# A change to a kernel

A Trainium2 kernel in raw Bass. Each change is traced through the code before it is run; then its result is given, and at the end why.

## The inputs

From the reference program:

~~~python
kernel_name = 'mk_perceiver_d1_seqx_r4_5a2f39'
~~~

The reference program's inputs, by name, type and shape:

~~~text
x: float32 [2, 256, 512]
ctx_2048: float32 [2, 4096, 512]
itok_BxS_0_1023: int32 [2, 256]
L0_xattn_W_kvc: float32 [512, 128]
L0_xattn_W_dq: float32 [512, 192]
L0_xattn_W_uq: float32 [192, 2048]
L0_xattn_W_qr: float32 [192, 1024]
L0_xattn_W_uk: float32 [128, 2048]
L0_xattn_W_kr: float32 [128, 64]
L0_xattn_W_uv: float32 [128, 2048]
L0_xattn_W_o: float32 [2048, 512]
L0_attn_Wq: float32 [512, 1024]
L0_attn_Wk: float32 [512, 512]
L0_attn_Wv: float32 [512, 512]
L0_attn_Wo: float32 [1024, 512]
L0_ffn_w_gate: float32 [1408, 512]
L0_ffn_w_up: float32 [1408, 512]
L0_ffn_w_down: float32 [512, 1408]
L0_ffn_up_reorder_index: int32 [512]
L0_ffn_down_reorder_index: int32 [1408]
~~~

## The kernel

This version passes the check below. Parts that the changes do not touch are left out, as marked.

~~~python
from contextlib import ExitStack, contextmanager
import numpy as np
import concourse.bass as bass
from concourse import mybir
F32 = mybir.dt.float32
BF16 = mybir.dt.bfloat16
I32 = mybir.dt.int32
U32 = mybir.dt.uint32
ALU = mybir.AluOpType
ACT = mybir.ActivationFunctionType
AX = mybir.AxisListType
P = 128
B, S, D = 2, 256, 512
LK = 4096
NT = B * S // P
TPB = S // P
DC = D // P
# ... lines 18 to 20 left out
WIN = LOOKBACK + 1
GQ = P // H
NG = P // GQ
GK = WIN * GQ
GN = 96
XSCALE = 1.0 / float(np.sqrt(np.float32(HD + R)))
NEG = -1e30
NH, NKV, AD = 16, 8, 64
REP = NH // NKV
SOFTCAP = 50.0
ASCALE = 256.0 ** -0.5
VW = 96
FI = 1408
FT = FI // NT
# ... lines 35 to 41 stand in the diff
        self.name, self.sem, self.step, self.n, self.base = name, sem, step, 0, 0
class Mark:
    def __init__(self, line, n, path):
        self.line, self.n, self.path = line, n, path
class Counter:
    def __init__(self, nc, es, plan):
        self.nc, self.es, self.plan = nc, es, plan
        self.new = {"K": {}, "opened": {}}
        self.lines, self.gates, self.stack, self.iters = {}, [], [], {}
        self.seen = {}
        self.eng = {"PE": nc.tensor, "ACT": nc.scalar, "DVE": nc.vector, "POOL": nc.gpsimd, "SP": nc.sync}
        self.spare = es.enter_context(nc.semaphore("s_spare"))
        for e in ("PE", "ACT", "DVE", "POOL"):
            self.line(e, 1)
    def line(self, name, step, software=False):
        assert not self.stack, "a line has to be made outside of the loops"
        ln = Line(name, self.es.enter_context(self.nc.semaphore("s_" + name)), step)
        self.lines[name] = ln
        off = 0 if software else max([k.get(name, 0) for k in self.plan["K"].values()] + [0])
        if off:
            self.nc.sync.sem_inc(ln.sem, off)
        ln.base = off
        return ln
# ... lines 65 to 67 left out
    def done(self, line, ins, *gates):
        ln = self.lines[line]
        ins.then_inc(ln.sem, ln.step)
        ln.n += ln.step
        m = Mark(ln, ln.n, self.path)
        for g in gates:
            g.opened[-1][line] = m
        return m
    def wait(self, engs, *gates):
        for e in engs.split():
            for g in gates:
                for d in range(len(g.opened) - 1, -1, -1):
                    for m in g.opened[d].values():
                        self.wait_mark(e, m)
                    if g.opened[d]:
                        break
                    if d > 0:
                        for m in self.plan["opened"].get(self.stack[d - 1][0], {}).get(g.name, {}).values():
                            self.wait_mark(e, m, prev=True)
    def wait_mark(self, eng, mark, prev=False):
        key = (eng, mark.line.name, mark.path, prev)
        if self.seen.get(key, -1) >= mark.n:
            return
        self.seen[key] = mark.n
        ln = self.lines[mark.line.name]
        v = mark.n + ln.base
        active = {x[0]: x[1] for x in self.stack}
        expr = None
        for lp in mark.path:
            k = self.plan["K"].get(lp, {}).get(mark.line.name, 0)
            if lp in active:
                if k:
                    expr = active[lp] * k if expr is None else expr + active[lp] * k
            else:
                v += (self.iters[lp] - 1) * k
# ... lines 103 to 108 stand in the diff
    @contextmanager
    def loop(self, name, n):
        if self.stack:
            self.hold(*self.eng)
        start = {k: ln.n for k, ln in self.lines.items()}
        with self.nc.Fori(0, n) as i:
            self.iters[name] = n
            self.stack.append((name, i))
            self.seen = {}
            for g in self.gates:
                g.opened.append({})
            yield i
            self.new["opened"][name] = {}
            for g in self.gates:
                inner = g.opened.pop()
                if inner:
                    self.new["opened"][name][g.name] = inner
                    g.opened[-1].update(inner)
            self.stack.pop()
            self.seen = {}
        ks = {}
        for k, ln in self.lines.items():
            d = ln.n - start.get(k, ln.n)
            ks[k] = d
            ln.n += d * (n - 1)
        self.new["K"][name] = ks
# ... lines 135 to 142 left out
        self.full, self.free = Gate(c, name + " full"), Gate(c, name + " free")
    def __getitem__(self, k):
        return self.t[k]
class Ring:
    def __init__(self, bufs):
        self.bufs, self.i, self.depth = bufs, 0, None
    def take(self):
        c = self.bufs[0].c
        if self.depth != c.path:
            self.depth, self.i = c.path, 0
        b = self.bufs[self.i % len(self.bufs)]
        self.i += 1
        return b
def build(nc, a, out, plan):
    with ExitStack() as es:
        c = Counter(nc, es, plan)
        T, A, V, G, SP = nc.tensor, nc.scalar, nc.vector, nc.gpsimd, nc.sync
        def sb(name, shape, dt=F32, scope=None):
            return Buf(c, name, (scope or es).enter_context(nc.sbuf_tensor(name, shape, dt)))
        banks = Ring([Buf(c, f"ps{i}", es.enter_context(nc.psum_tensor(f"ps{i}", [P, 512], F32))) for i in range(7)])
        psO = Buf(c, "psO", es.enter_context(nc.psum_tensor("psO", [P, 512], F32)))
        def dma_line(buf, software=False):
            ln = "d_" + buf.name
            if ln not in c.lines:
                c.line(ln, 16, software)
            return ln
        def load(buf, dst, src, eng="SP"):
            ln = dma_line(buf)
            h = c.eng[eng]
            with nc.allow_non_contiguous_dma(reason="strided weight or index layouts"):
                return c.done(ln, h.dma_start(dst, src), buf.full)
        wait, done = c.wait, c.done
        turn = [0]
        def evac(dst, dst_ap, bank, bank_ap, eng=None):
            if eng is None:
                eng = ("ACT", "DVE")[turn[0] % 2]
                turn[0] += 1
            wait(eng, bank.full)
            if eng == "ACT":
                ins = A.activation(dst_ap, bank_ap, ACT.Copy)
            else:
                ins = V.tensor_copy(dst_ap, bank_ap)
            return done(eng, ins, dst.full, bank.free)
        ident = sb("ident", [P, P])
        x1 = sb("x1", [P, NT * D])
        tab = sb("tab", [P, NT * P])
        half = sb("half", [P, 1])
        hN = sb("hN", [P, D])
        hT = sb("hT", [P, D])
        st = sb("st", [P, 12])
        wq = sb("wq", [P, DC * NH * AD])
# ... lines 194 to 200 stand in the diff
            done("DVE", V.bn_stats(st[:, 0:6], xin), st.full)
            wait("DVE", st.full)
            c.hold("DVE")
            done("DVE", V.bn_aggr(st[:, 6:8], st[:, 0:6]), st.full)
            wait("DVE", st.full)
            done("DVE", V.tensor_scalar(st[:, 8:9], st[:, 7:8], EPS, None, ALU.add), st.full)
            wait("POOL", st.full)
# ... lines 208 to 214 stand in the diff
            wait("PE", hN.full)
            wait("PE", ident.full)
            for k in range(DC):
                ins = T.transpose(ps[:, k * P:(k + 1) * P], hN[:, k * P:(k + 1) * P], ident[:])
            done("PE", ins, ps.full, hN.free)
            wait("ACT", hT.free)
            evac(hT, hT[:], ps, ps[:], "ACT")
        def matmuls(parts, *gates):
            for o, terms in parts:
                for n, (l, rh) in enumerate(terms):
                    ins = T.matmul(o, l, rh, start=n == 0, stop=n == len(terms) - 1)
            return done("PE", ins, *gates)
        def rope(ps, heads, cs, sn, ra, rb, dst, dst_ap):
# ... lines 228 to 235 left out
            done("DVE", V.tensor_tensor(av, xv, cs.unsqueeze(1).to_broadcast([P, heads, AD]), ALU.mult), ra.full)
            for d0, s0 in ((0, hf), (hf, 0)):
                m = done("DVE", V.tensor_tensor(bv[:, :, d0:d0 + hf], xv[:, :, s0:s0 + hf],
                                              sn[:, d0:d0 + hf].unsqueeze(1).to_broadcast([P, heads, hf]), ALU.mult), rb.full, ps.free)
            wait("POOL", ra.full)
            wait("POOL", rb.full)
            done("POOL", G.tensor_tensor(dst_ap.rearrange("p (h c d) -> p h c d", h=heads, c=2),
                                       av.unsqueeze(2).to_broadcast([P, heads, 2, AD]),
                                       bv.unsqueeze(2).to_broadcast([P, heads, 2, AD]), ALU.add), dst.full, ra.free, rb.free)
        with ExitStack() as xs:
# ... lines 246 to 273 left out
            done("DVE", V.tensor_copy(seg[:, 0:NT], segi[:]), seg.full)
            wait("DVE", seg.full)
            done("DVE", V.tensor_copy(seg[:, NT:NT + 1], seg[:, 0:1]), seg.full)
            wait("DVE", seg.full)
            done("DVE", V.tensor_scalar(beg[:], seg[:], -float(LOOKBACK), 0.0, ALU.add, ALU.max), beg.full)
            wait("DVE", beg.full)
            done("DVE", V.tensor_scalar(beg[:], beg[:], float(LK - WIN), None, ALU.min), beg.full)
            wait("DVE", beg.full)
            done("DVE", V.tensor_tensor(upos[:], seg[:, 0:NT], beg[:, 0:NT], ALU.subtract), upos.full)
            def gather(t):
# ... lines 284 to 286 left out
                done("DVE", V.tensor_tensor(idxc[:], beg[:, bass.ds(t, 1)], bstart[:, bass.ds(t, 1)], ALU.add), idxc.full)
                done("DVE", V.tensor_copy(idxr[:], beg[:, bass.ds(t, 1)]), idxr.full)
                for buf, idx, src in ((cg, idxc, a["ctx"].rearrange("b s d -> (b s) d")), (rt, idxr, a["ktab"])):
                    ln = dma_line(buf, software=True)
                    wait("POOL", buf.free)
# ... lines 292 to 303 left out
            wait("SP", wqr_hi.full)
# ... lines 305 to 307 left out
            wait("DVE", ident.full)
            done("DVE", V.tensor_copy(eg[:].rearrange("p (q h) -> p q h", h=H),
                                    ident[:].unsqueeze(2).to_broadcast([P, P, H])), eg.full)
            with ExitStack() as hs:
# ... lines 312 to 320 left out
                with c.loop("heads", H // HU) as hi:
                    for s in range(HU):
                        w = sets[s]
                        col = hi * (HU * HD) + s * HD
                        for k, src in (("uq_lo", a["W_uq"][0:QLO, bass.ds(col, HD)]),
# ... lines 326 to 329 left out
                            wait("SP", w[k].free)
# ... lines 331 to 341 left out
                        pg = banks.take()
                        wait("PE", pg.free)
# ... lines 344 to 347 left out
                        pv = banks.take()
                        wait("PE", pv.free)
# ... lines 350 to 352 left out
            for e in ("PE", "ACT", "DVE", "POOL", "SP"):
                for o in ("PE", "ACT", "DVE"):
                    c.wait_mark(e, Mark(c.lines[o], c.lines[o].n, ()))
# ... lines 356 to 374 left out
            for b_ in (kc, kr):
                zeroed = done("POOL", G.memset(b_[:, NG * GK:], 0.0), b_.full)
            for e in ("PE", "ACT", "DVE"):
                c.wait_mark(e, zeroed)
            def by_hq(buf, h0, n):
                return buf[:].rearrange("p (q h) -> p h q", h=H)[:, h0:h0 + n, :]
            with c.loop("tiles", NT) as ti:
                xin = x1[:, bass.ds(ti * D, D)]
# ... lines 383 to 387 left out
                done("DVE", V.tensor_scalar(mtmp[:, 0:GK], pat[:, GK:], uc, NEG, ALU.is_gt, ALU.mult), mtmp.full)
                done("DVE", V.tensor_scalar(mtmp[:, GK:], pat[:, GK:], uc, -float(LOOKBACK), ALU.subtract, ALU.is_lt), mtmp.full)
                wait("DVE", mtmp.full)
                m1 = done("DVE", V.scalar_tensor_tensor(mtmp[:, GK:], mtmp[:, GK:], NEG, mtmp[:, 0:GK], ALU.mult, ALU.add), mtmp.full)
                wait("DVE", mtmp.full)
                done("DVE", V.tensor_tensor(msk[:, 0:GK], mtmp[:, GK:], pat[:, 0:GK], ALU.add), msk.full, mtmp.free)
                wait("PE", cg.full)
                wait("ACT DVE", kc.free)
                for s in range(WIN // 3):
                    cb = ct.take()
                    wait("ACT DVE", cb.free)
                    for jj in range(3):
                        ps = banks.take()
                        wait("PE", ps.free)
                        for k in range(DC):
                            o = (3 * s + jj) * D + k * P
                            ins = T.transpose(ps[:, k * P:(k + 1) * P], cg[:, o:o + P], ident[:])
# ... lines 405 to 413 left out
                    src = ps[:, 0:3 * P].rearrange("p (j g q) -> p j g q", j=3, g=NG)
                    dst = kc[:, 0:NG * GK].rearrange("p (g j q) -> p j g q", g=NG, j=WIN)[:, 3 * s:3 * s + 3]
# ... lines 416 to 418 left out
                for s in range(WIN // 3):
                    ps = banks.take()
                    wait("PE", ps.free)
                    for jj in range(3):
                        ins = T.transpose(ps[:, jj * P:(jj + 1) * P], rt[:, (3 * s + jj) * P:(3 * s + jj + 1) * P], ident[:])
# ... lines 424 to 466 left out
                    done("DVE", V.tensor_tensor(kr[:, s * 3 * P:(s + 1) * 3 * P], ps[:, 0:3 * P],
                                              rtT[:, s * 3 * P:(s + 1) * 3 * P], ALU.mult), kr.full, ps.free, rtT.free)
                wait("ACT DVE", qr.free)
                wait("PE", qn.full)
                for n in range(4):
                    ps = banks.take()
                    wait("PE", ps.free)
                    for i in range(4):
                        ins = T.transpose(ps[:, i * P:(i + 1) * P], qn[:, (4 * n + i) * P:(4 * n + i + 1) * P], ident[:])
# ... lines 476 to 482 left out
                def scores(n):
# ... lines 484 to 491 left out
                    sv = ps[:, 0:4 * GN].rearrange("p (g k) -> p g k", g=4)[:, :, 0:GK]
                    pv = p[:].rearrange("p (g k) -> p g k", g=4)
# ... lines 494 to 496 left out
                    done("DVE", V.tensor_reduce(s[:, 0:4], sv, AX.X, ALU.max), s.full)
                    wait("DVE", s.full)
                    done("DVE", V.tensor_tensor(pv, sv, s[:, 0:4].unsqueeze(2).to_broadcast([P, 4, GK]), ALU.subtract), p.full, ps.free)
# ... lines 500 to 502 left out
                    done("DVE", V.tensor_reduce(s[:, 4:8], pv, AX.X, ALU.add), s.full)
# ... lines 504 to 507 left out
                    done("POOL", G.tensor_tensor(pv, pv, s[:, 8:12].unsqueeze(2).to_broadcast([P, 4, GK]), ALU.mult), p.full, s.free)
                    return p
                def values(n, p):
# ... lines 511 to 513 left out
                    for i in range(4):
                        ins = T.transpose(ps[0:GK, i * P:(i + 1) * P], p[:, i * GK:(i + 1) * GK], ident[:])
# ... lines 516 to 525 left out
                def key_rows(n):
                    ps = banks.take()
                    wait("PE", ps.free)
                    for i in range(4):
                        g = 4 * n + i
                        ins = T.transpose(ps[0:GK, i * P:(i + 1) * P], kc[:, g * GK:(g + 1) * GK], ident[:])
# ... lines 532 to 549 left out
                wait("PE", psO.free)
# ... lines 551 to 553 left out
                matmuls([(psO[:], [(ov[:, h, :], vo[:, h * D:(h + 1) * D]) for h in range(H)])], psO.full, oc.free)
                wait("DVE", psO.full)
                done("DVE", V.tensor_tensor(xin, psO[:], xin, ALU.add), x1.full, psO.free)
        for e in ("PE", "ACT", "DVE", "POOL", "SP"):
            for o in ("PE", "ACT", "DVE", "POOL", "d_cg", "d_rt"):
                c.wait_mark(e, Mark(c.lines[o], c.lines[o].n, ()))
        qwg = sb("qwg", [P, DC * FI], BF16)
        qwu = sb("qwu", [P, DC * FI], BF16)
        qwd = sb("qwd", [P, NFC * D], BF16)
        wsg = sb("wsg", [P, FI])
        wsu = sb("wsu", [P, FI])
# ... lines 565 to 611 stand in the diff
            wao = ssb("wao", [P, 8 * D])
            sn = ssb("sn", [P, NH * 2 * AD])
            kn2 = ssb("kn2", [P, NKV * P])
            sa, sbb = ssb("sa", [P, 512]), ssb("sbb", [P, 512])
            qT = ssb("qT", [P, NH * S])
            kT = ssb("kT", [P, NKV * S])
            v1 = ssb("v1", [P, TPB * NKV * VW])
            px = Ring([ssb(f"px{i}", [P, 3 * REP * P]) for i in range(2)])
            tri = ssb("tri", [P, P])
# ... lines 621 to 635 stand in the diff
            load(tri, tri[:], a["tri"])
            v1v = v1[:].rearrange("p (x w) -> p x w", w=VW)
            done("DVE", V.memset(v1v[:, :, AD:AD + 1], 1.0), v1.full)
            vz = done("DVE", V.memset(v1v[:, :, AD + 1:], 0.0), v1.full)
# ... lines 640 to 687 stand in the diff
                with c.loop("btiles", TPB) as t:
                    ti = b * TPB + t
                    xin = x1[:, bass.ds(ti * D, D)]
                    layer_norm(xin)
                    transpose_h()
                    wait("PE", hT.full)
                    for w in (wq, wk, wv):
                        wait("PE", w.full)
                    cos, sin = tab[:, bass.ds(ti * P, AD)], tab[:, bass.ds(ti * P + AD, AD)]
                    wait("POOL", sn.free)
                    for n in range(2):
                        ps = banks.take()
                        wait("PE", ps.free)
                        matmuls([(ps[:], [(hT[:, k * P:(k + 1) * P], wq[:, k * 1024 + n * 512:k * 1024 + (n + 1) * 512])
                                              for k in range(DC)])], ps.full, hT.free)
                        rope(ps, 8, cos, sin, sa, sbb, sn, sn[:, n * 1024:(n + 1) * 1024])
                    ps = banks.take()
                    wait("PE", ps.free)
                    matmuls([(ps[:], [(hT[:, k * P:(k + 1) * P], wk[:, k * 512:(k + 1) * 512]) for k in range(DC)])], ps.full, hT.free)
                    wait("DVE", ps.full)
                    wait("DVE", kn2.free)
                    kv = ps[:].rearrange("p (h d) -> p h d", h=NKV)
                    ko = kn2[:].rearrange("p (h d) -> p h d", h=NKV)
                    done("DVE", V.tensor_tensor(ko[:, :, 0:AD], kv, cos.unsqueeze(1).to_broadcast([P, NKV, AD]), ALU.mult), kn2.full)
                    for d0, s0 in ((0, AD // 2), (AD // 2, 0)):
                        done("DVE", V.tensor_tensor(ko[:, :, AD + d0:AD + d0 + AD // 2], kv[:, :, s0:s0 + AD // 2],
                                                  sin[:, d0:d0 + AD // 2].unsqueeze(1).to_broadcast([P, NKV, AD // 2]), ALU.mult), kn2.full, ps.free)
                    ps = banks.take()
                    wait("PE", ps.free)
                    matmuls([(ps[:], [(hT[:, k * P:(k + 1) * P], wv[:, k * 512:(k + 1) * 512]) for k in range(DC)])], ps.full, hT.free)
                    evac(v1, v1[:, bass.ds(t * (NKV * VW), NKV * VW)].rearrange("p (h w) -> p h w", w=VW)[:, :, 0:AD], ps,
                         ps[:].rearrange("p (h d) -> p h d", h=NKV), "ACT")
                    wait("PE", kn2.full)
                    for n in range(2):
                        ps = banks.take()
                        wait("PE", ps.free)
                        for i in range(4):
                            ins = T.transpose(ps[:, i * P:(i + 1) * P], kn2[:, (4 * n + i) * P:(4 * n + i + 1) * P], ident[:])
                        done("PE", ins, ps.full, kn2.free)
                        evac(kT, kT[:].rearrange("p (h s) -> p h s", s=S)[:, 4 * n:4 * n + 4, bass.ds(t * P, P)], ps,
                             ps[:].rearrange("p (h q) -> p h q", h=4))
                    wait("PE", sn.full)
                    for n in range(4):
                        ps = banks.take()
                        wait("PE", ps.free)
                        for i in range(4):
                            ins = T.transpose(ps[:, i * P:(i + 1) * P], sn[:, (4 * n + i) * P:(4 * n + i + 1) * P], ident[:])
# ... lines 735 to 741 stand in the diff
                wait("DVE", yn.free)
                def att_scores(kh):
                    q3 = qT[:, kh * REP * S:(kh + 1) * REP * S].rearrange("p (r q) -> p r q", r=REP)
                    p0 = banks.take()
                    wait("PE", p0.free)
                    matmuls([(p0[:], [(kT[:, kh * S:kh * S + P], qT[:, kh * REP * S:(kh + 1) * REP * S])])], p0.full, kT.free, qT.free)
                    p1 = banks.take()
                    wait("PE", p1.free)
                    matmuls([(p1[:, 0:REP * P], [(kT[:, kh * S + P:(kh + 1) * S], q3[:, :, P:S])])], p1.full, kT.free, qT.free)
# ... lines 751 to 753 left out
                    done("ACT", A.activation(x[:, 0:REP * S], p0[:], ACT.Tanh, scale=ASCALE / SOFTCAP), x.full, p0.free)
                    wait("ACT", p1.full)
                    done("ACT", A.activation(x[:, REP * S:], p1[:, 0:REP * P], ACT.Tanh, scale=ASCALE / SOFTCAP), x.full, p1.free)
                    wait("ACT", x.full)
                    done("ACT", A.activation(x[:], x[:], ACT.Exp, scale=SOFTCAP), x.full)
# ... lines 759 to 762 left out
                    for d in (d0, d1):
                        done("POOL", G.tensor_tensor(d, d, tri[:].unsqueeze(1).to_broadcast([P, REP, P]), ALU.mult), x.full)
                    return x
                def att_values(kh, x):
                    y = banks.take()
                    wait("PE", y.free)
                    wait("PE", x.full)
                    va, vb = v1[:, kh * VW:(kh + 1) * VW], v1[:, (NKV + kh) * VW:(NKV + kh + 1) * VW]
                    parts = [(y[:, r * VW:(r + 1) * VW], [(x[:, r * S:r * S + P], va)]) for r in range(REP)]
                    parts += [(y[:, (REP + r) * VW:(REP + r + 1) * VW],
                               [(x[:, r * S + P:(r + 1) * S], va), (x[:, REP * S + r * P:REP * S + (r + 1) * P], vb)])
                              for r in range(REP)]
                    matmuls(parts, y.full, x.free, v1.free)
                    rd = rden.take()
                    wait("DVE", y.full)
                    wait("DVE", rd.free)
                    yv = y[:, 0:2 * REP * VW].rearrange("p (t r w) -> p t r w", t=TPB, w=VW)
                    done("DVE", V.reciprocal(rd[:], y[:, AD:AD + (2 * REP - 1) * VW + 1:VW]), rd.full)
                    wait("DVE", rd.full)
# ... lines 782 to 792 stand in the diff
                    wait("ACT DVE", yT.free)
                    for n in range(2):
                        ps = banks.take()
                        wait("PE", ps.free)
                        for i in range(4):
                            o = qt * NH * AD + (4 * n + i) * P
                            ins = T.transpose(ps[:, i * P:(i + 1) * P], yn[:, o:o + P], ident[:])
                        done("PE", ins, ps.full, yn.free)
                        evac(yT, yT[:, n * 512:(n + 1) * 512], ps, ps[:])
                    wait("PE", psO.free)
                    wait("PE", yT.full)
                    matmuls([(psO[:], [(yT[:, k * P:(k + 1) * P], wao[:, k * D:(k + 1) * D]) for k in range(8)])], psO.full, yT.free)
                    xo = x1[:, bass.ds(b * (TPB * D) + qt * D, D)]
                    wait("DVE", psO.full)
                    done("DVE", V.tensor_tensor(xo, psO[:], xo, ALU.add), x1.full, psO.free)
# ... lines 808 to 895 stand in the diff
    f = np.float32
    half = R // 2
    inv = (1.0 / 10000.0 ** (np.arange(half, dtype=np.float64) / half)).astype(f)
    ang = (np.arange(LK, dtype=f)[:, None] * inv).astype(f)
    cos, sin = np.cos(ang), np.sin(ang)
    ktab = np.concatenate([cos, cos, -sin, sin], axis=1).astype(f)
    q = np.arange(P)
    own = np.where((np.arange(GK)[None, :] % GQ) == (q[:, None] % GQ), 0.0, NEG)
    place = np.broadcast_to(np.arange(GK) // GQ, (P, GK))
    tiles = np.minimum(np.arange(NT + 1), NT) % NT
    return {
        "eye": np.eye(P, dtype=f),
        "tri": np.triu(np.ones((P, P), f)),
        "ktab": ktab,
        "qtab": np.concatenate([ktab[:S]] * B, axis=0),
        "pat": np.concatenate([own, place], axis=1).astype(f),
        "bstart": np.broadcast_to((tiles // TPB * LK).astype(f), (P, NT + 1)).copy(),
    }
NAMES = {
# ... lines 915 to 918 left out
    "w_gate": "L0_ffn_w_gate", "w_up": "L0_ffn_w_up", "w_down": "L0_ffn_w_down",
    "d_idx": "L0_ffn_down_reorder_index",
}
def kernel(**inputs):
# ... lines 923 to 932 left out
    _, plan = program({"K": {}, "opened": {}})
    nc, _ = program(plan)
    r = run(nc, [arrays], core_ids=[0])
    return r.results[0]["out_0"]
~~~

## The check

Each version is built for the chip and then run in the instruction-level simulator with its race detector on. The run must end, and the outputs must be finite and agree with the reference within bounds. A version can fail by a data race, a semaphore race, a deadlock, NaN or inf, wrong values, a read of memory that it has not written, or a refusal by the build. The simulator fills memory that was never written with NaN and refuses most reads of bytes that still belong to an earlier tile.

## Change 1, to the kernel above

~~~diff
--- before.py
+++ after.py
@@ -35,7 +35,6 @@
 FCH = [(0, 128), (128, 128), (256, 96)]
 NFC = NT * len(FCH)
 FP8_MAX = 448.0
-FCOLS = [(0, 512), (512, 512), (1024, 384)]
 EPS = 1e-5
 class Line:
     def __init__(self, name, sem, step):
@@ -103,6 +102,8 @@
         if prev:
             v -= self.plan["K"].get(mark.path[-1], {}).get(mark.line.name, 0)
         self.eng[eng].wait_ge(ln.sem, v if expr is None else expr + v)
+        if eng == "SP":
+            self.hold(eng)
     def hold(self, *engs):
         for e in engs:
             self.eng[e].sem_inc(self.spare, 1)
@@ -194,7 +195,7 @@
         load(ident, ident[:], a["eye"])
         load(x1, x1[:].rearrange("p (t d) -> p t d", t=NT), a["x"].rearrange("b (t p) d -> p (b t) d", p=P))
         done("POOL", G.memset(half[:], -0.5), half.full)
-        def layer_norm(xin):
+        def layer_norm(xin, st=st, hN=hN):
             wait("DVE", x1.full)
             wait("POOL", half.full)
             wait("DVE", st.free)
@@ -208,7 +209,7 @@
             done("POOL", G.tensor_tensor(st[:, 9:10], st[:, 8:9], half[:], ALU.pow), st.full)
             wait("DVE", hN.free)
             wait("DVE", st.full)
-            m = done("DVE", V.tensor_scalar(hN[:], xin, st[:, 6:7], st[:, 9:10], ALU.subtract, ALU.mult), hN.full, st.free, x1.free)
+            done("DVE", V.tensor_scalar(hN[:], xin, st[:, 6:7], st[:, 9:10], ALU.subtract, ALU.mult), hN.full, st.free, x1.free)
         def transpose_h():
             ps = banks.take()
             wait("PE", ps.free)
@@ -565,47 +566,43 @@
         wsd = sb("wsd", [P, D])
         identb = sb("identb", [P, P], BF16)
         ones = sb("ones", [P, P])
-        yq, mq = sb("yq", [P, FI]), sb("mq", [P, FI])
-        qs = sb("qs", [P, 4])
         done("DVE", V.tensor_copy(identb[:], ident[:]), identb.full)
         done("POOL", G.memset(ones[:], 1.0), ones.full)
         zeroed = done("POOL", G.memset(qwd[:], 0.0), qwd.full)
-        def quantise(src, src_ap, n, rows, dst, dst_ap, *gates):
-            wait("DVE", src.full)
-            wait("DVE", qs.free)
-            done("DVE", V.tensor_reduce(qs[0:rows, 0:1], src_ap, AX.X, ALU.max, apply_absolute_value=True), qs.full)
-            wait("DVE", qs.full)
-            done("DVE", V.reciprocal(qs[0:rows, 1:2], qs[0:rows, 0:1]), qs.full)
-            wait("DVE", qs.full)
-            done("DVE", V.tensor_scalar(qs[0:rows, 3:4], qs[0:rows, 1:2], FP8_MAX, None, ALU.mult), qs.full)
-            done("DVE", V.tensor_scalar(qs[0:rows, 2:3], qs[0:rows, 0:1], 1.0 / FP8_MAX, None, ALU.mult), qs.full)
-            y, m = yq[0:rows, 0:n], mq[0:rows, 0:n]
-            wait("ACT", yq.free)
-            wait("DVE", mq.free)
-            wait("ACT", src.full)
-            wait("ACT", qs.full)
-            done("ACT", A.activation(y, src_ap, ACT.Copy, scale=qs[0:rows, 3:4]), yq.full, src.free, qs.free)
-            wait("DVE", yq.full)
-            done("DVE", V.tensor_scalar(m.bitcast(U32), y.bitcast(U32), 0x7F800000, 0x00400000,
-                                      ALU.bitwise_and, ALU.bitwise_or), mq.full)
-            wait("DVE", mq.full)
-            done("DVE", V.tensor_scalar(m, m, 1.5 * 2.0 ** -6, 2.0 ** 20, ALU.max, ALU.mult), mq.full)
-            wait("POOL", mq.full)
-            wait("POOL", yq.full)
-            done("POOL", G.tensor_tensor(y, y, m, ALU.add), yq.full)
-            wait("DVE", yq.full)
-            wait("DVE", dst.free)
-            return done("DVE", V.tensor_tensor(dst_ap, y, m, ALU.subtract), dst.full, yq.free, mq.free, *gates)
-        def spread(scale_ap, rows, dst, dst_ap):
-            wait("DVE", dg.free)
-            wait("DVE", ident.full)
-            done("DVE", V.tensor_scalar(dg[0:rows, 0:rows], ident[0:rows, 0:rows], scale_ap, None, ALU.mult), dg.full, qs.free)
+        def quant_scale(src, src_ap, segs, y, y_ap, s):
+            rows = src_ap.shape[0]
+            sv = src_ap.rearrange("p (s n) -> p s n", s=segs)
+            yv = y_ap.rearrange("p (s n) -> p s n", s=segs)
+            top, mul, inv, sc = (s[0:rows, i * 2:i * 2 + segs] for i in range(4))
+            wait("DVE", src.full, s.free)
+            done("DVE", V.tensor_reduce(top, sv, AX.X, ALU.max, apply_absolute_value=True), s.full)
+            wait("DVE", s.full)
+            done("DVE", V.reciprocal(inv, top), s.full)
+            wait("DVE", s.full)
+            done("DVE", V.tensor_scalar(mul, inv, FP8_MAX, None, ALU.mult), s.full)
+            scaled = done("DVE", V.tensor_scalar(sc, top, 1.0 / FP8_MAX, None, ALU.mult), s.full)
+            wait("ACT", src.full, s.full, y.free)
+            for i in range(segs):
+                done("ACT", A.activation(yv[:, i], sv[:, i], ACT.Copy, scale=mul[:, i:i + 1]), y.full, src.free, s.free)
+            return sc
+        def quant_magic(y, y_ap, m, m_ap):
+            wait("DVE", y.full, m.free)
+            done("DVE", V.tensor_scalar(m_ap.bitcast(U32), y_ap.bitcast(U32), 0x7F800000, 0x00400000,
+                                        ALU.bitwise_and, ALU.bitwise_or), m.full)
+            wait("DVE", m.full)
+            done("DVE", V.tensor_scalar(m_ap, m_ap, 1.5 * 2.0 ** -6, 2.0 ** 20, ALU.max, ALU.mult), m.full)
+            wait("POOL", m.full, y.full)
+            done("POOL", G.tensor_tensor(y_ap, y_ap, m_ap, ALU.add), y.full)
+        def quant_out(y, y_ap, m, m_ap, dst, dst_ap):
+            wait("DVE", y.full, m.full, dst.free)
+            done("DVE", V.tensor_tensor(dst_ap, y_ap, m_ap, ALU.subtract), dst.full, y.free, m.free)
+        def spread(s, scale_ap, rows, dst, dst_ap, dg):
+            wait("DVE", dg.free, s.full, ident.full)
+            done("DVE", V.tensor_scalar(dg[0:rows, 0:rows], ident[0:rows, 0:rows], scale_ap, None, ALU.mult), dg.full, s.free)
             ps = banks.take()
-            wait("PE", ps.free)
-            wait("PE", dg.full)
-            wait("PE", ones.full)
+            wait("PE", ps.free, dg.full, ones.full)
             matmuls([(ps[:, 0:rows], [(ones[0:rows, :], dg[0:rows, 0:rows])])], ps.full, dg.free)
-            evac(dst, dst_ap, ps, ps[:, 0:rows])
+            evac(dst, dst_ap, ps, ps[:, 0:rows], "ACT")
         with ExitStack() as ss:
             ssb = lambda n, s, d=F32: sb(n, s, d, ss)
             wk, wv = ssb("wk", [P, DC * NKV * AD]), ssb("wv", [P, DC * NKV * AD])
@@ -621,15 +618,18 @@
             rden = Ring([ssb(f"rden{i}", [P, 2 * REP]) for i in range(2)])
             yn = ssb("yn", [P, TPB * NH * AD])
             yT = ssb("yT", [P, NH * AD])
-            wr = Ring([ssb(f"wr{i}", [P, D]) for i in range(2)])
-            wdr = ssb("wdr", [P, FI])
-            di = Ring([ssb(f"di{i}", [P, 1], I32) for i in range(3)])
+            wr = [ssb(f"wr{i}", [P, FI]) for i in range(3)]
+            wm = [ssb(f"wm{i}", [P, FI]) for i in range(2)]
+            wsc = [ssb(f"wsc{i}", [P, 8]) for i in range(3)]
+            di = [ssb(f"di{i}", [P, 1], I32) for i in range(3)]
             wb = ssb("wb", [P, FI], BF16)
-            dg = ssb("dg", [P, P])
-            for buf in (*di.bufs, wdr):
+            dgs = Ring([ssb(f"dg{i}", [P, P]) for i in range(2)])
+            for buf in di:
                 dma_line(buf)
-            for buf in wr.bufs:
-                dma_line(buf, software=True)
+            for buf in wr:
+                c.line("g_" + buf.name, 16, software=True)
+                if buf is not wr[2]:
+                    c.line("d_" + buf.name, 16)
             load(wk, wk[:].rearrange("p (k n) -> p k n", k=DC), a["Wk"].rearrange("(k p) n -> p k n", p=P))
             load(wv, wv[:].rearrange("p (k n) -> p k n", k=DC), a["Wv"].rearrange("(k p) n -> p k n", p=P))
             load(wao, wao[:].rearrange("p (k n) -> p k n", k=8), a["Wo"].rearrange("(k p) n -> p k n", p=P))
@@ -640,48 +640,71 @@
             for e in ("PE", "ACT", "DVE"):
                 c.wait_mark(e, vz)
                 c.wait_mark(e, zeroed)
-            def quantise_weights(ti):
-                for s, (o, n) in enumerate(FCH):
-                    d = di.take()
+            NPC = TPB * (len(FCH) + 1)
+            def piece(b, p):
+                ti, s = b * TPB + p // (len(FCH) + 1), p % (len(FCH) + 1)
+                o, n = FCH[s] if s < len(FCH) else (None, P)
+                return ti, o, n, wr[p % 3], wm[p % 2], wsc[p % 3]
+            def fetch_index(b, p):
+                ti, o, n, _, _, _ = piece(b, p)
+                if o is not None:
+                    d = di[p % 3]
                     wait("SP", d.free)
                     load(d, d[0:n, :], a["d_idx"].rearrange("(n o) -> n o", o=1)[bass.ds(ti * FT + o, n), :])
-                    for src, qw, ws in ((a["w_gate"], qwg, wsg), (a["w_up"], qwu, wsu)):
-                        w = wr.take()
-                        ln = dma_line(w)
-                        wait("POOL", w.free)
-                        wait("POOL", d.full)
-                        c.hold("POOL")
-                        done(ln, G.indirect_dma_start(w[0:n, :], None, src,
-                                                      bass.IndirectOffsetOnAxis(ap=d[0:n, 0:1], axis=0)), w.full)
-                        quantise(w, w[0:n, :], D, n, wb, wb[0:n, 0:D], d.free)
-                        spread(qs[0:n, 2:3], n, ws, ws[:, bass.ds(ti * FT + o, n)])
+            def fetch(b, p):
+                ti, o, n, w, _, _ = piece(b, p)
+                if o is None:
+                    wait("SP", w.free)
+                    done("d_" + w.name, SP.dma_start(w[:], a["w_down"][bass.ds(ti * P, P), :]), w.full)
+                    return
+                d = di[p % 3]
+                wait("POOL", w.free, d.full)
+                for i, src in enumerate((a["w_gate"], a["w_up"])):
+                    c.hold("POOL")
+                    done("g_" + w.name, G.indirect_dma_start(w[0:n, i * D:(i + 1) * D], None, src,
+                                                             bass.IndirectOffsetOnAxis(ap=d[0:n, 0:1], axis=0)), w.full, d.free)
+            def piece_scale(b, p):
+                _, o, n, w, _, s = piece(b, p)
+                ap = w[:] if o is None else w[0:n, 0:2 * D]
+                quant_scale(w, ap, 1 if o is None else 2, w, ap, s)
+            def piece_magic(b, p):
+                _, o, n, w, m, _ = piece(b, p)
+                e = FI if o is None else 2 * D
+                quant_magic(w, w[0:n, 0:e], m, m[0:n, 0:e])
+            def piece_out(b, p):
+                ti, o, n, w, m, s = piece(b, p)
+                e = FI if o is None else 2 * D
+                quant_out(w, w[0:n, 0:e], m, m[0:n, 0:e], wb, wb[0:n, 0:e])
+                if o is None:
+                    spread(s, s[:, 6:7], P, wsd, wsd[:, bass.ds(ti * P, P)], dgs.take())
+                    wait("PE", wb.full, identb.full)
+                    for i in range(NT):
                         ps = banks.take()
                         wait("PE", ps.free)
-                        wait("PE", wb.full)
-                        wait("PE", identb.full)
                         pb = ps[:].bitcast(BF16)
-                        for k in range(DC):
-                            ins = T.transpose(pb[:, k * P:k * P + n], wb[0:n, k * P:(k + 1) * P], identb[0:n, 0:n])
+                        for k, (o, n) in enumerate(FCH):
+                            ins = T.transpose(pb[0:n, k * P:(k + 1) * P], wb[:, i * FT + o:i * FT + o + n], identb[:])
                         done("PE", ins, ps.full, wb.free)
-                        evac(qw, qw[:].rearrange("p (k m) -> p k m", k=DC)[:, :, bass.ds(ti * FT + o, n)], ps,
-                             pb[:, 0:DC * P].rearrange("p (k m) -> p k m", k=DC)[:, :, 0:n], "ACT")
-                wait("SP", wdr.free)
-                load(wdr, wdr[:], a["w_down"][bass.ds(ti * P, P), :])
-                quantise(wdr, wdr[:], FI, P, wb, wb[:])
-                spread(qs[:, 2:3], P, wsd, wsd[:, bass.ds(ti * P, P)])
-                for i in range(NT):
-                    ps = banks.take()
-                    wait("PE", ps.free)
-                    wait("PE", wb.full)
+                        qv = qwd[:].rearrange("p (c o) -> p c o", o=D)
+                        pv = pb[:, 0:3 * P].rearrange("p (s o) -> p s o", s=3)
+                        evac(qwd, qv[:, 3 * i:3 * i + 2, bass.ds(ti * P, P)], ps, pv[:, 0:2, :], "ACT")
+                        evac(qwd, qv[0:FCH[2][1], 3 * i + 2, bass.ds(ti * P, P)], ps, pv[0:FCH[2][1], 2, :], "ACT")
+                    return
+                for i, (qw, ws) in enumerate(((qwg, wsg), (qwu, wsu))):
+                    spread(s, s[0:n, 6 + i:7 + i], n, ws, ws[:, bass.ds(ti * FT + o, n)], dgs.take())
+                    ps = banks.take()
+                    wait("PE", ps.free, wb.full, identb.full)
                     pb = ps[:].bitcast(BF16)
-                    for s, (o, n) in enumerate(FCH):
-                        ins = T.transpose(pb[0:n, s * P:(s + 1) * P], wb[:, i * FT + o:i * FT + o + n], identb[:])
+                    for k in range(DC):
+                        ins = T.transpose(pb[:, k * P:k * P + n], wb[0:n, i * D + k * P:i * D + (k + 1) * P], identb[0:n, 0:n])
                     done("PE", ins, ps.full, wb.free)
-                    qv = qwd[:].rearrange("p (c o) -> p c o", o=D)
-                    pv = pb[:, 0:3 * P].rearrange("p (s o) -> p s o", s=3)
-                    evac(qwd, qv[:, 3 * i:3 * i + 2, bass.ds(ti * P, P)], ps, pv[:, 0:2, :], "ACT")
-                    evac(qwd, qv[0:FCH[2][1], 3 * i + 2, bass.ds(ti * P, P)], ps, pv[0:FCH[2][1], 2, :], "ACT")
+                    evac(qw, qw[:].rearrange("p (k m) -> p k m", k=DC)[:, :, bass.ds(ti * FT + o, n)], ps,
+                         pb[:, 0:DC * P].rearrange("p (k m) -> p k m", k=DC)[:, :, 0:n], "ACT")
             with c.loop("batches", B) as b:
+                for p in range(3):
+                    fetch_index(b, p)
+                fetch(b, 0)
+                fetch(b, 1)
                 wait("ACT DVE", qT.free)
                 wait("ACT DVE", kT.free)
                 wait("ACT DVE", v1.free)
@@ -735,7 +758,6 @@
                         done("PE", ins, ps.full, sn.free)
                         evac(qT, qT[:].rearrange("p (h s) -> p h s", s=S)[:, 4 * n:4 * n + 4, bass.ds(t * P, P)], ps,
                              ps[:].rearrange("p (h q) -> p h q", h=4))
-                    quantise_weights(ti)
                 wait("PE", qT.full)
                 wait("PE", kT.full)
                 wait("PE", v1.full)
@@ -782,11 +804,21 @@
                     done("DVE", V.tensor_tensor(
                         yn[:].rearrange("p (t r w) -> p t r w", t=TPB, w=AD)[:, :, kh * REP:(kh + 1) * REP, :], yv[:, :, :, 0:AD],
                         rd[:].rearrange("p (t r) -> p t r", t=TPB).unsqueeze(3).to_broadcast([P, TPB, REP, AD]), ALU.mult), yn.full, y.free, rd.free)
+                assert NPC == NKV
                 x_prev = att_scores(0)
                 for kh in range(NKV):
                     x_next = att_scores(kh + 1) if kh + 1 < NKV else None
+                    piece_scale(b, kh)
                     att_values(kh, x_prev)
+                    if kh:
+                        piece_out(b, kh - 1)
+                    piece_magic(b, kh)
+                    if kh + 2 < NPC:
+                        fetch(b, kh + 2)
+                    if kh + 3 < NPC:
+                        fetch_index(b, kh + 3)
                     x_prev = x_next
+                piece_out(b, NPC - 1)
                 wait("PE", yn.full)
                 wait("PE", wao.full)
                 for qt in range(TPB):
@@ -808,88 +840,107 @@
         for e in ("PE", "ACT", "DVE", "POOL", "SP"):
             for o in ("PE", "ACT", "DVE", "POOL"):
                 c.wait_mark(e, Mark(c.lines[o], c.lines[o].n, ()))
-        xq = sb("xq", [P, D], BF16)
-        xqT = sb("xqT", [P, D], BF16)
-        gb, ub = sb("gb", [P, FI]), sb("ub", [P, FI])
-        tq = sb("tq", [P, FI], BF16)
-        tqT = sb("tqT", [P, NFC * P], BF16)
-        sx = sb("sx", [P, 2])
-        ot = sb("ot", [P, D])
+        TU = 2
+        tiles = [dict(
+            st=sb(f"st_{u}", [P, 12]), hN=sb(f"hN_{u}", [P, D]), xq=sb(f"xq_{u}", [P, D], BF16),
+            xm=sb(f"xm_{u}", [P, D]), xs=sb(f"xs_{u}", [P, 8]), xqT=sb(f"xqT_{u}", [P, D], BF16),
+            g=[sb(f"g{i}_{u}", [P, FT]) for i in range(NT)], t=[sb(f"t{i}_{u}", [P, FT]) for i in range(NT)],
+            tops=sb(f"tops_{u}", [P, NT]), ts=sb(f"ts_{u}", [P, 4]),
+            tq=[sb(f"tq{i}_{u}", [P, FT], BF16) for i in range(NT)],
+            tqT=[sb(f"tqT{i}_{u}", [P, len(FCH) * P], BF16) for i in range(NT)],
+            ot=sb(f"ot_{u}", [P, D])) for u in range(TU)]
         c.line("d_out", 16)
-        zeroed = done("POOL", G.memset(tqT[:], 0.0), tqT.full)
+        for tile in tiles:
+            for b_ in tile["tqT"]:
+                zeroed = done("POOL", G.memset(b_[:], 0.0), b_.full)
         for e in ("ACT", "DVE"):
             c.wait_mark(e, zeroed)
         wait("DVE", x1.full)
-        with c.loop("ffn", NT) as ti:
+        def ffn(ti, w):
             xin = x1[:, bass.ds(ti * D, D)]
-            layer_norm(xin)
-            quantise(hN, hN[:], D, P, xq, xq[:])
-            wait("DVE", sx.free)
-            wait("DVE", qs.full)
-            done("DVE", V.tensor_copy(sx[:, 0:1], qs[:, 2:3]), sx.full, qs.free)
+            hN, xq, xm, xs, xqT, ts, ot = (w[k] for k in ("hN", "xq", "xm", "xs", "xqT", "ts", "ot"))
+            layer_norm(xin, w["st"], hN)
+            yield
+            quant_scale(hN, hN[:], 1, hN, hN[:], xs)
+            yield
+            quant_magic(hN, hN[:], xm, xm[:])
+            yield
+            quant_out(hN, hN[:], xm, xm[:], xq, xq[:])
             ps = banks.take()
-            wait("PE", ps.free)
-            wait("PE", xq.full)
-            wait("PE", identb.full)
+            wait("PE", ps.free, xq.full, identb.full)
             pb = ps[:].bitcast(BF16)
             for k in range(DC):
                 ins = T.transpose(pb[:, k * P:(k + 1) * P], xq[:, k * P:(k + 1) * P], identb[:])
             done("PE", ins, ps.full, xq.free)
             wait("ACT", xqT.free)
             evac(xqT, xqT[:], ps, pb[:, 0:D], "ACT")
-            wait("PE", xqT.full)
-            wait("ACT DVE", sx.full)
-            wait("ACT", gb.free)
-            wait("DVE", ub.free)
-            for o, n in FCOLS:
+            yield
+            wait("PE", xqT.full, qwg.full, qwu.full)
+            for i, (g, t) in enumerate(zip(w["g"], w["t"])):
+                o = i * FT
+                pg, pu = banks.take(), banks.take()
+                for ps, qw in ((pg, qwg), (pu, qwu)):
+                    wait("PE", ps.free)
+                    matmuls([(ps[:, 0:FT], [(xqT[:, k * P:(k + 1) * P], qw[:, k * FI + o:k * FI + o + FT]) for k in range(DC)])],
+                            ps.full, xqT.free)
+                wait("ACT", pg.full, xs.full, g.free)
+                done("ACT", A.activation(g[:], pg[:, 0:FT], ACT.Copy, scale=xs[:, 6:7]), g.full, pg.free, xs.free)
+                wait("DVE", pu.full, wsu.full, xs.full, t.free)
+                done("DVE", V.scalar_tensor_tensor(t[:], pu[:, 0:FT], xs[:, 6:7], wsu[:, o:o + FT], ALU.mult, ALU.mult),
+                     t.full, pu.free, xs.free)
+                wait("POOL", g.full, wsg.full)
+                done("POOL", G.tensor_tensor(g[:], g[:], wsg[:, o:o + FT], ALU.mult), g.full)
+            yield
+            tops = w["tops"]
+            wait("DVE", tops.free)
+            for i, (g, t) in enumerate(zip(w["g"], w["t"])):
+                wait("ACT", g.full)
+                done("ACT", A.activation(g[:], g[:], ACT.Silu), g.full)
+                wait("DVE", g.full, t.full)
+                done("DVE", V.tensor_tensor(t[:], t[:], g[:], ALU.mult), t.full, g.free)
+                wait("DVE", t.full)
+                done("DVE", V.tensor_reduce(tops[:, i:i + 1], t[:], AX.X, ALU.max, apply_absolute_value=True), tops.full)
+            yield
+            wait("DVE", tops.full, ts.free)
+            done("DVE", V.tensor_reduce(ts[:, 0:1], tops[:], AX.X, ALU.max), ts.full, tops.free)
+            wait("DVE", ts.full)
+            done("DVE", V.reciprocal(ts[:, 3:4], ts[:, 0:1]), ts.full)
+            wait("DVE", ts.full)
+            done("DVE", V.tensor_scalar(ts[:, 1:2], ts[:, 3:4], FP8_MAX, None, ALU.mult), ts.full)
+            done("DVE", V.tensor_scalar(ts[:, 2:3], ts[:, 0:1], 1.0 / FP8_MAX, None, ALU.mult), ts.full)
+            for t in w["t"]:
+                wait("ACT", ts.full, t.full)
+                done("ACT", A.activation(t[:], t[:], ACT.Copy, scale=ts[:, 1:2]), t.full, ts.free)
+            yield
+            for g, t in zip(w["g"], w["t"]):
+                quant_magic(t, t[:], g, g[:])
+            yield
+            wait("PE", identb.full)
+            for g, t, tq, tqT in zip(w["g"], w["t"], w["tq"], w["tqT"]):
+                quant_out(t, t[:], g, g[:], tq, tq[:])
                 ps = banks.take()
-                wait("PE", ps.free)
-                wait("PE", qwg.full)
-                wait("PE", qwu.full)
-                matmuls([(ps[:, 0:n], [(xqT[:, k * P:(k + 1) * P], qwg[:, k * FI + o:k * FI + o + n]) for k in range(DC)])], ps.full, xqT.free)
-                wait("ACT", ps.full)
-                done("ACT", A.activation(gb[:, o:o + n], ps[:, 0:n], ACT.Copy, scale=sx[:, 0:1]), gb.full, ps.free, sx.free)
-                ps = banks.take()
-                wait("PE", ps.free)
-                matmuls([(ps[:, 0:n], [(xqT[:, k * P:(k + 1) * P], qwu[:, k * FI + o:k * FI + o + n]) for k in range(DC)])], ps.full, xqT.free)
-                wait("DVE", ps.full)
-                wait("DVE", wsu.full)
-                done("DVE", V.scalar_tensor_tensor(ub[:, o:o + n], ps[:, 0:n], sx[:, 0:1], wsu[:, o:o + n], ALU.mult, ALU.mult), ub.full, ps.free, sx.free)
-            wait("POOL", wsg.full)
-            wait("POOL", gb.full)
-            done("POOL", G.tensor_tensor(gb[:], gb[:], wsg[:], ALU.mult), gb.full)
-            wait("ACT", gb.full)
-            done("ACT", A.activation(gb[:], gb[:], ACT.Silu), gb.full)
-            wait("DVE", gb.full)
-            wait("DVE", ub.full)
-            done("DVE", V.tensor_tensor(ub[:], ub[:], gb[:], ALU.mult), ub.full, gb.free)
-            quantise(ub, ub[:], FI, P, tq, tq[:])
-            wait("DVE", qs.full)
-            done("DVE", V.tensor_copy(sx[:, 1:2], qs[:, 2:3]), sx.full, qs.free)
-            wait("ACT", tqT.free)
-            wait("PE", tq.full)
-            for i in range(NT):
-                ps = banks.take()
-                wait("PE", ps.free)
+                wait("PE", ps.free, tq.full)
                 pb = ps[:].bitcast(BF16)
                 for s, (o, n) in enumerate(FCH):
-                    ins = T.transpose(pb[0:n, s * P:(s + 1) * P], tq[:, i * FT + o:i * FT + o + n], identb[:])
+                    ins = T.transpose(pb[0:n, s * P:(s + 1) * P], tq[:, o:o + n], identb[:])
                 done("PE", ins, ps.full, tq.free)
-                evac(tqT, tqT[:, 3 * i * P:(3 * i + 2) * P], ps, pb[:, 0:2 * P], "ACT")
-                evac(tqT, tqT[0:FCH[2][1], (3 * i + 2) * P:(3 * i + 3) * P], ps, pb[0:FCH[2][1], 2 * P:3 * P], "ACT")
-            wait("PE", psO.free)
-            wait("PE", tqT.full)
-            wait("PE", qwd.full)
-            matmuls([(psO[:], [(tqT[:, k * P:(k + 1) * P], qwd[:, k * D:(k + 1) * D]) for k in range(NFC)])], psO.full, tqT.free)
-            wait("DVE", psO.full)
-            wait("DVE", sx.full)
-            wait("DVE", wsd.full)
-            wait("DVE", ot.free)
-            done("DVE", V.scalar_tensor_tensor(ot[:], psO[:], sx[:, 1:2], wsd[:], ALU.mult, ALU.mult), ot.full, psO.free, sx.free)
-            wait("DVE", ot.full)
-            done("DVE", V.tensor_tensor(ot[:], ot[:], xin, ALU.add), ot.full)
+                wait("ACT", tqT.free)
+                evac(tqT, tqT[:, 0:2 * P], ps, pb[:, 0:2 * P], "ACT")
+                evac(tqT, tqT[0:FCH[2][1], 2 * P:3 * P], ps, pb[0:FCH[2][1], 2 * P:3 * P], "ACT")
+            yield
+            wait("PE", psO.free, qwd.full, *(x.full for x in w["tqT"]))
+            matmuls([(psO[:], [(w["tqT"][k // 3][:, k % 3 * P:(k % 3 + 1) * P], qwd[:, k * D:(k + 1) * D])
+                               for k in range(NFC)])], psO.full, *(x.free for x in w["tqT"]))
+            wait("DVE", psO.full, ts.full, wsd.full, ot.free)
+            done("DVE", V.scalar_tensor_tensor(ot[:], psO[:], ts[:, 2:3], wsd[:], ALU.mult, ALU.mult), ot.full, psO.free, ts.free)
+            wait("POOL", ot.full)
+            done("POOL", G.tensor_tensor(ot[:], ot[:], xin, ALU.add), ot.full)
             wait("SP", ot.full)
             done("d_out", SP.dma_start(out.rearrange("b s d -> (b s) d")[bass.ds(ti * P, P), :], ot[:]), ot.free)
+        with c.loop("ffn", NT // TU) as step:
+            running = [ffn(step * TU + u, tiles[u]) for u in range(TU)]
+            while running:
+                running = [f for f in running if next(f, "end") != "end"]
         c.wait_mark("SP", Mark(c.lines["d_out"], c.lines["d_out"].n, ()))
         return c.new
 def constants():
~~~

### Trace

1. The diff, in order.
 - `FCOLS` goes.
 - `wait_mark` adds `self.hold(eng)` after each SP wait, which increments `s_spare`.
 - `layer_norm` takes `st` and `hN` as arguments; an unused `m` goes.
 - `yq`, `mq`, `qs` and `quantise` are replaced by `quant_scale`, `quant_magic` and `quant_out`, which work in place; `spread` takes a `dg`.
 - The weight scope gets `wr` x3, `wm` x2, `wsc` x3, `di` x3, two `dg`, and lines `g_wr*` and `d_wr0`, `d_wr1`.
 - `quantise_weights` becomes eight pieces per batch, spread over the attention heads; it leaves `btiles`.
 - The FFN loop runs `NT // TU` = 2 steps, each with two interleaved generators, own buffers per `u`, and one line `d_out`.

2. SP hold. `s_spare` is incremented by several engines; no printed line waits on it. It changes no counted line.

3. Space in the weight scope, in bytes per partition. Outer: ident 512, x1 8192, tab 2048, half 4, hN 2048, hT 2048, st 48, wq 16384 = 31284. Then qwg and qwu 22528, qwd 12288, wsg and wsu 11264, wsd 2048, identb 256, ones 512 = 48896; running 80180. Scope: wk and wv 16384, wao 16384, sn 8192, kn2 4096, sa and sbb 4096, qT 16384, kT 8192, v1 6144, px 6144, tri 512, rden 32, yn 8192, yT 4096 = 98848. New: wr 16896, wm 11264, wsc 96, di 12, wb 2816, dg 1024 = 32108. Total 211136. The Trainium skill (SBUF) gives 224 KiB less a 16 KiB scratch, about 208 KiB. That leaves about 1,700 bytes; padding the few tiny tensors to 32 bytes costs under 200. It fits, narrowly. The FFN tiles need 25408 bytes each, 50816 on top of 80180.

4. Piece numbering. `NPC = TPB * (len(FCH) + 1)` = 2 * 4 = 8, and NKV = 8, so the assert holds. Pieces 3 and 7 are down pieces, on wr0 and wr1; wr2 never holds one, matching `if buf is not wr[2]`. Index buffer p % 3 pairs with `g_wr{p%3}`.

5. Is a `wr` slot refilled too early? At kh = 1, `piece_out(b, 0)` precedes `fetch(b, 3)` into wr0; SP waits on `w.free`, holding the ACT mark from scaling piece 0 and the DVE mark from `quant_out`. At kh = 5, `fetch(b, 7)` follows `piece_out(b, 4)` on wr1. In batch 1, `fetch(b, 0)` finds the gate empty and uses the planned marks of piece 6. The POOL add and the earlier DVE reads lie before that DVE mark by waits. Closed.

6. Two gathers share `g_wr0`. Both add 16, and readers wait on the last mark only: 32 for piece 0, 64 for piece 6. Piece 6 is issued after `w.free`, hence after 32 was complete. `d.free` in batch 1 asks for 64, the full sum; at batch 0 the expression is 0. No partial count is ever awaited there.

7. `quant_scale` with segs = 2: top 0:2, mul 2:4, inv 4:6, sc 6:8, inside 8 columns; spread uses `6 + i`. With segs = 1, sc is 6:7, which is what `xs[:, 6:7]` and `s[:, 6:7]` read. ACT writes `w` in place after `s.full`, whose DVE mark follows the reduction. `wm[kh % 2]` was released by `piece_out(kh - 2)`; `wsc` by `piece_out(kh - 3)`. `wb` is rewritten only after `wb.free`, the PE mark of the piece's transposes.

8. New waits all refer to work issued earlier in the trace or one iteration back, so the in-order queues form no cycle. Bank takes each wait on `ps.free`; an FT-wide output is 352 * 4 = 1408 bytes, within one 2 KiB bank. POOL's new ops (`g * wsg`, `ot + xin`, `t + m`) have SBUF operands only.

9. FFN buffers. `g` is written by ACT after `g.free`, multiplied on POOL, Silu on ACT, consumed by DVE, then reused as the magic buffer on DVE after `g.free`. `t` goes DVE, ACT (after `ts.full` and `t.full`), DVE read, POOL, DVE. `tqT` rows 96 to 127 come from the POOL memset, which ACT awaited before any evacuation that PE awaits. `psO` is handed from u = 0 to u = 1 through `psO.free`. These hold.

10. Output line. The question: does a wait on `ot_u.free` identify the DMA that reads `ot_u`? Each step runs `done("d_out", SP.dma_start(...), ot.free)` for u = 0, then u = 1. Trip marks are n = 16 for ot_0 and n = 32 for ot_1; K for `d_out` in "ffn" is 32, so base = 32.
 - Step 0: DVE awaits `ot_0.free` at 16 + 32 - 32 + 0 = 16, met by the base.
 - Step 1: DVE awaits 16 + 32 = 48, that is base plus 16.

11. What SP does between the two DMAs: `wait("SP", ot.full)` for ot_1, then the start. That gate holds DVE and POOL marks only; nothing on SP waits for DMA 0's completion. So both output DMAs of step 0 may be in flight, both adding to `s_d_out`, towards 64. The value 48 can be reached by a mixture of increments from both. The skill page on DMA says that two DMAs in flight sharing a semaphore let a wait for the earlier one pass before it has landed, that completion is not FIFO per issuing engine, and that one semaphore per in-flight slot is needed.

12. Does another wait order it? Step 1's DVE write to `ot_0` is `scalar_tensor_tensor(ot[:], psO[:], ...)`, whose waits are `psO.full, ts.full, wsd.full, ot.free`; only the last concerns the DMA. The ot_1 wait, at 64, comes after it. The old loop had one output DMA per trip and awaited its full count, so this ambiguity is new. It depends on the structure rather than the data.

13. Weighing: all reuse in the weight pipeline closes by per-buffer gates, and space fits. The one open place is `d_out`, with an intermediate threshold over two concurrent DMAs; the memory overlap on ot_0 would follow from it. A checker of semaphores should report the ambiguous wait first. The residual doubt is whether two DMAs on one SP queue are treated as ordered. Forecast: a semaphore race in the FFN loop.

Verdict before the run: it fails with a semaphore race (chance of passing: 27 in 100).

### Result

The version failed with a semaphore race.

~~~text
SemaphoreRace: DVE (I-4646) waits for semaphore $151 s_d_out >= 48, which can be met by SP (I-4679) (incremented it to 48) and also by SP (I-4742) (incremented it to 64): on hardware the wait may pass after either.
~~~

## Trying a fix

Steps 10 to 12 found this fault. DVE I-4646 is the step 1 write to `ot_0`, asking `s_d_out` for 48, base 32 plus 16. SP I-4679 and I-4742 are the two output DMAs, counted to 48 and 64. Each `ot_u` needs its own line.

~~~diff
--- before.py
+++ after.py
@@ -850,5 +850,6 @@
             tqT=[sb(f"tqT{i}_{u}", [P, len(FCH) * P], BF16) for i in range(NT)],
             ot=sb(f"ot_{u}", [P, D])) for u in range(TU)]
-        c.line("d_out", 16)
+        for tile in tiles:
+            dma_line(tile["ot"])
         for tile in tiles:
             for b_ in tile["tqT"]:
@@ -937,10 +938,12 @@
             done("POOL", G.tensor_tensor(ot[:], ot[:], xin, ALU.add), ot.full)
             wait("SP", ot.full)
-            done("d_out", SP.dma_start(out.rearrange("b s d -> (b s) d")[bass.ds(ti * P, P), :], ot[:]), ot.free)
+            done(dma_line(ot), SP.dma_start(out.rearrange("b s d -> (b s) d")[bass.ds(ti * P, P), :], ot[:]), ot.free)
         with c.loop("ffn", NT // TU) as step:
             running = [ffn(step * TU + u, tiles[u]) for u in range(TU)]
             while running:
                 running = [f for f in running if next(f, "end") != "end"]
-        c.wait_mark("SP", Mark(c.lines["d_out"], c.lines["d_out"].n, ()))
+        for tile in tiles:
+            ln = c.lines[dma_line(tile["ot"])]
+            c.wait_mark("SP", Mark(ln, ln.n, ()))
         return c.new
 def constants():
~~~

Each line now counts 16 per step with base 16. DVE asks for 16 in step 0 and 32 in step 1, and the next DMA on that line follows that wait through `ot.full`. Both lines are made before the loop, and SP awaits 48 on each at the end. The cost is one more semaphore and no SBUF. The shared `g_wr` lines are always awaited at their full sums. A second, hidden fault is the remaining risk. Chance of passing: 86 in 100.

The patched version passed the check.

The run confirms that two per-buffer output lines clear the report and that the check finds nothing further; it was not run on a chip. The patch cures the fault: each `ot.free` wait now counts only its own buffer's DMA. It orders nothing extra, keeps both output DMAs free to overlap, and gives up one semaphore. Its three edits ran together, so none is proven alone. No other printed place shows the slip.

## Why change 1 failed

For a wait for at least a count of DMA increments, an increment that it did not count is safe only when it is ordered after the wait or after the increments that the wait counted. The second output DMA was ordered after neither. The Trainium skill on DMA gives the matching rule: one semaphore per in-flight slot. Before the change, the next trip's full-count wait came before the next output DMA.

On a chip DVE could overwrite `ot_0` while it is still being read; not run, and timing may hide it.

The trace in hindsight. The trace's forecast was right, and steps 10 to 12 decided it.

One step is false. Step 3 says "The FFN tiles need 25408 bytes each, 50816"; with the 48-byte `st` the sum is 25456 each, 50912 for two. Nothing turns on it. Its weight-scope total, 211136, recounts.

The result settles the doubt in step 13: the checker does not treat these two DMAs' increments of `s_d_out` as ordered. The patched version, which leaves the weight pipeline as it was, bears out the conclusions of steps 3 to 9 for this check, apart from that sum. Besides step 2's "no printed line", steps 5, 6 and 10 use `path` and `Gate`, whose definitions are left out; the reported count agrees with step 10's reading of them.

To carry over. When a loop body is duplicated over several buffers, check that each buffer's DMA keeps its own semaphore, or that every wait asks for the full sum of the DMAs that can be in flight on it: a wait for an intermediate count is ambiguous if a second DMA on that semaphore can be issued before the first is known to be complete.
